# A change to a kernel

A Trainium2 kernel in raw Bass. Each change is traced through the code before it is run; then its result is given, and at the end why.

## The inputs

From the reference program:

~~~python
kernel_name = 'mk_conv_preact_d4_conv_nhwc128_46fb7a'
~~~

The reference program's inputs, by name, type and shape:

~~~text
x: float32 [16, 64, 64, 128]
L0_conv_w_qkv: float32 [128, 384]
L0_conv_w_out: float32 [128, 128]
L0_conv_b_out: float32 [128]
L0_conv_g_ln: float32 [128]
L0_conv_b_ln: float32 [128]
L1_conv_w1: float32 [128, 128, 16, 2]
L1_conv_w2: float32 [128, 128, 16, 2]
L1_conv_ff_w0: float32 [128, 512]
L1_conv_ff_b0: float32 [512]
L1_conv_ff_w1: float32 [512, 128]
L1_conv_ff_b1: float32 [128]
L1_conv_ln_g: float32 [128]
L1_conv_ln_b: float32 [128]
L2_conv_in_proj_w: float32 [512, 128]
L2_conv_conv_w: float32 [256, 1, 3, 3]
L2_conv_conv_b: float32 [256]
L2_conv_x_proj_w: float32 [4, 40, 256]
L2_conv_dt_proj_w: float32 [4, 256, 8]
L2_conv_dt_proj_b: float32 [4, 256]
L2_conv_A_logs: float32 [1024, 16]
L2_conv_Ds: float32 [1024]
L2_conv_norm_g: float32 [256]
L2_conv_norm_b: float32 [256]
L2_conv_out_proj_w: float32 [128, 256]
L3_conv_w1: float32 [4, 32, 32]
L3_conv_dw: float32 [3, 3, 1, 128]
L3_conv_in_proj_w: float32 [256, 128]
L3_conv_conv1d_w: float32 [128, 3]
L3_conv_conv1d_b: float32 [128]
L3_conv_x_proj_w: float32 [24, 128]
L3_conv_dt_proj_w: float32 [128, 8]
L3_conv_dt_proj_b: float32 [128]
L3_conv_A_log: float32 [128, 8]
L3_conv_D_param: float32 [128]
L3_conv_out_proj_w: float32 [128, 128]
L3_conv_gamma: float32 [128]
L3_conv_beta: float32 [128]
L3_conv_w2: float32 [4, 32, 32]
L3_conv_wout: float32 [4, 32, 32]
~~~

## The kernel

This version passes the check below. Parts that the changes do not touch are left out, as marked.

~~~python
import numpy as np
import concourse.bass as bass
from concourse import mybir
from contextlib import ExitStack
LAYERS = 4
P = 128
HW = 64
L = HW * HW
NT = 512
NCH = L // NT
ROWS = NT // HW
PW = HW + 2
MODES = 16
HEADS, DH = 4, 32
KDIR = 4
SN = 16
SN3 = 8
# ... lines 18 to 50 left out
def program(nc, x_in, consts, d, out):
    fp32, bf16 = mybir.dt.float32, mybir.dt.bfloat16
    ALU, ACT, AXX = mybir.AluOpType, mybir.ActivationFunctionType, mybir.AxisListType.X
    MUL, ADD, SUB, MAX = ALU.mult, ALU.add, ALU.subtract, ALU.max
    B = x_in.shape[0]
    ctx = ExitStack()
    with ctx:
# ... lines 58 to 63 left out
        def sample_sem(name):
            s = sem(name)
            persistent.append(s)
            return s
        X = sb("X", L)
        XN = sb("XN", PW * PW)
        BIG1 = sb("BIG1", 2 * L + 8)
        BIG2 = sb("BIG2", 2 * L)
        WORK = sb("WORK", 14848)
        CST = sb("CST", NCONST)
        WK = sb("WK", P); WQV = sb("WQV", 2 * P); WO0 = sb("WO0", P)
        FW0 = sb("FW0", 4 * P); FW1 = sb("FW1", 4 * P)
        WZ2 = sb("WZ2", 2 * P); TAP2 = sb("TAP2", 9 * 2 * P); WO2 = sb("WO2", 2 * P)
        XP2 = sb("XP2", KDIR * 2 * 104); DTW2 = sb("DTW2", KDIR * 2 * P)
        DTB2 = sb("DTB2", KDIR * 2); AN2 = sb("AN2", KDIR * 2 * SN)
        BD1 = sb("BD1", P); TAP3 = sb("TAP3", 9 * P); WU3 = sb("WU3", P); TAPU3 = sb("TAPU3", 3 * P)
        WZ3 = sb("WZ3", P); XP3 = sb("XP3", 104); DTW3 = sb("DTW3", P); DTB3 = sb("DTB3", 1)
        AN3 = sb("AN3", SN3); WO3 = sb("WO3", P); W23 = sb("W23", P); WOUT3 = sb("WOUT3", P)
        SEL = sb("SEL", 32 * P, bf16)
        VEC = sb("VEC", 64)
        SM = sb("SM", 64)
        GST = sb("GST", NCH * 6)
# ... lines 86 to 92 stand in the diff
        EYE = cst["eye"]
        PS = ctx.enter_context(nc.psum_tensor("PS", [P, 8, NT], fp32))
        def bank(i):
            return PS[:, i, :]
        XNF = XN[:, 0:L]
        XN3 = XN[:, :].rearrange("p (h w) -> p h w", w=PW)
        def xn_tap(j, t):
            r, c = ROWS * j + t // 3, t % 3
            return XN3[:, r:r + ROWS, c:c + HW]
        def xn_mid(j):
            return xn_tap(j, 4)
        def ch(j, w=NT):
            return slice(j * w, (j + 1) * w)
        KC = BIG1[:, 0:L]
        KT = BIG1[:, L:2 * L]
        VT = WORK[:, 0:L]
        QT = WORK[:, L:2 * L]
        QC = WORK[:, 2 * L:3 * L]
# ... lines 111 to 113 left out
        T0 = 3 * L
        SQ = [WORK[:, T0 + NT * i:T0 + NT * (i + 1)] for i in range(2)]
        RS = [WORK[:, T0 + NT * i:T0 + NT * (i + 1)] for i in (2, 3)]
        LV = WORK[:, T0 + 4 * NT:T0 + 5 * NT]
        SPEC = BIG2[:, :].rearrange("p (x y r o) -> p x y r o", x=2, y=MODES, r=2)
        HF = BIG1[:, 0:L]
        XT = [WORK[:, NT * i:NT * (i + 1)] for i in range(2)]
        S1 = [a.rearrange("p (y b m) -> p y b m", y=MODES, b=3)
              for a in (BIG1[:, L:L + 3 * 1024], WORK[:, 1024:4096])]
        FS = [WORK[:, L + 2048 * i:L + 2048 * (i + 1)] for i in range(2)]
        FT = [WORK[:, 2 * L + 2048 * i:2 * L + 2048 * (i + 1)] for i in range(2)]
        H1 = [WORK[:, 2048 * i:2048 * (i + 1)] for i in range(2)]
        TB = [sb(f"TB{i}", NT, bf16) for i in range(2)]
        class Scan:
            def __init__(s, tag, halves, states, dirs, at, u0, y0, xp, dtw, dtb, an, hst, d0):
                s.tag, s.halves, s.states, s.dirs = tag, halves, states, dirs
                (s.p_xp, s.p_c1, s.p_r1, s.p_c2, s.p_r2, s.p_c3, s.p_dt, s.p_sp, s.p_cb, s.p_du) = at
                w = halves * NT
                at_col = [0]
                def take(n):
                    at_col[0] += n
                    return WORK[:, at_col[0] - n:at_col[0]]
                s.A = [take(w) for _ in range(2)]
                s.Bq = [take(w) for _ in range(4)]
                s.DT = [take(w) for _ in range(2)]
# ... lines 139 to 145 stand in the diff
                s.split_cast = sample_sem(tag + "_split_cast")
# ... lines 147 to 153 stand in the diff
                s.c_bcast = sample_sem(tag + "_c_bcast")
                s.decay = sample_sem(tag + "_decay")
                s.drive = sample_sem(tag + "_drive")
                s.scanned = sample_sem(tag + "_scanned")
                s.carried = sample_sem(tag + "_carried")
                s.weighed = sample_sem(tag + "_weighed")
                s.summed = sample_sem(tag + "_summed")
                s.y_taken = sample_sem(tag + "_y_taken")
            def cols(s, big, start, k, pos):
                v = big[:, start:start + s.halves * L]
                if k % 2 == 0:
                    return v.rearrange("p (d l) -> p d l", l=L)[:, :, bass.ds(pos * NT, NT)]
                return v.rearrange("p (d h w) -> p d w h", h=HW, w=HW)[:, :, bass.ds(pos * ROWS, ROWS), :]
            def like(s, ap, k):
                if k % 2 == 0:
                    return ap.rearrange("p (d l) -> p d l", l=NT)
                return ap.rearrange("p (d w h) -> p d w h", w=ROWS, h=HW)
# ... lines 171 to 185 stand in the diff
            v = c * per_chunk + (k * NCH * per_chunk + off)
            if isinstance(v, int) and v <= 0:
                return
            e.wait_ge(s, v)
        Z2 = BIG1[:, :2 * L].rearrange("p (d l) -> p d l", l=L)
        Y2 = BIG2[:, :].rearrange("p (d l) -> p d l", l=L)
        Q2 = [WORK[:, 1024 * i:1024 * (i + 1)].rearrange("p (d l) -> p d l", l=NT) for i in range(2)]
        R2 = [WORK[:, 2048 + NT * i:2048 + NT * (i + 1)] for i in range(2)]
        LV2 = WORK[:, 3072:3584]
        X1 = BIG1[:, 0:L + 2]
        X2G = BIG1[:, 0:L]
        U3 = BIG1[:, L + 4:2 * L + 4]
        Y3 = BIG2[:, 0:L]
        Z3 = BIG2[:, L:2 * L]
        weights_in = sem("weights_in"); zeroed = sem("zeroed"); vec_setup = sem("vec_setup")
        act_setup = sem("act_setup"); pe_setup = sem("pe_setup"); vec_ready = sem("vec_ready")
        sample_done = sem("sample_done"); next_sample = sem("next_sample")
        x_loaded = sample_sem("x_loaded"); spec_loaded = sample_sem("spec_loaded"); x_stored = sample_sem("x_stored")
# ... lines 204 to 230 left out
        XP2v = XP2[:, :].rearrange("p (k d c) -> p k d c", k=KDIR, d=2)
        LOADS = [(CST[:, :], consts), (VEC[:, 0:len(names)], d["vecs"]), (WK[:, :], d["wk"]), (WQV[:, :], d["wqv"]),
# ... lines 233 to 235 left out
                 (DTW2[96:96 + RANK, :], d["dtw2"]), (DTB2[:, :], d["dtb2"]), (AN2[:, :], d["al2"]),
                 (TAP3[:, :], d["dw3"].partition_broadcast(P)), (WU3[:, :], d["inpu3"]), (WZ3[:, :], d["inpz3"]),
                 (TAPU3[:, :], d["cw3"].partition_broadcast(P)), (DTW3[96:96 + RANK, :], d["dtw3"]),
                 (DTB3[:, :], d["dtb3"]), (AN3[:, :], d["al3"]), (WO3[:, :], d["wo3"]), (XP3[:, 96:104], d["xdt3"])]
# ... lines 240 to 243 left out
        BLOCKS += [(XP3[:, 32 * r:32 * r + 2 * SN3], d["xbc3"]) for r in range(3)]
        NLOADS = 16 * (len(LOADS) + len(BLOCKS))
        @block.sync
        def _(e):
# ... lines 248 to 253 left out
            with e.Fori(0, B) as b:
                e.dma_start(X[:, :], x_in[bass.ds(b, 1), :, :].rearrange("o p l -> (o p) l")).then_inc(x_loaded, 16)
                e.dma_start(BIG2[:, 0:L], d["spec1"]).then_inc(spec_loaded, 16)
                e.dma_start(BIG2[:, L:2 * L], d["spec2"]).then_inc(spec_loaded, 16)
                e.wait_ge(x_added, NCH * LAYERS)
                e.dma_start(out[bass.ds(b, 1), :, :].rearrange("o p l -> (o p) l"), X[:, :]).then_inc(x_stored, 16)
                e.wait_ge(x_stored, 16)
                e.wait_ge(sample_done, 4)
                for s in persistent + [sample_done]:
                    e.sem_clear(s)
                e.sem_inc(next_sample, 1)
        def meet(e, b):
            e.sem_inc(sample_done, 1)
            e.wait_ge(next_sample, b + 1)
        @block.gpsimd
        def _(e):
            for t in (BD1, W23, WOUT3):
                nc.gpsimd.memset(t[:, :], 0.0).then_inc(zeroed, 1)
# ... lines 272 to 284 stand in the diff
                        after(e, S.b_copied, N, k, c, n + 1)
                        after(e, S.summed, N, k, c, n - 3)
                        q = S.Bq[n % 4].rearrange("p (d l) -> p d l", l=NT)
# ... lines 288 to 295 stand in the diff
                if LAYERS > 2:
                    e.wait_ge(gn_stats, 3)
                    nc.gpsimd.memset(XN3[:, 0, :], 0.0).then_inc(frame_zero, 1)
                    nc.gpsimd.memset(XN3[:, PW - 1, :], 0.0).then_inc(frame_zero, 1)
                    edge = XN[:, PW - 1:PW - 1 + (PW - 1) * PW].rearrange("p (h w) -> p h w", w=PW)[:, :, 0:2]
                    e.wait_ge(frame_zero, 2)
                    nc.gpsimd.memset(edge, 0.0).then_inc(frame_zero, 1)
                    scan(S2)
                    for j in range(NCH):
                        e.wait_ge(y_norm, j + 1)
                        e.wait_ge(z_act, 2 * NCH)
                        nc.gpsimd.tensor_tensor(Y2[:, :, ch(j)], Y2[:, :, ch(j)], Z2[:, :, ch(j)], MUL).then_inc(y_gated, 1)
                if LAYERS > 3:
                    e.wait_ge(y_gated, NCH)
                    e.wait_ge(y_out, NCH)
                    nc.gpsimd.memset(X1[:, 0:2], 0.0).then_inc(pad3, 1)
                    scan(S3)
                    for j in range(NCH):
                        e.wait_ge(S3.y_taken, j + 1)
                        e.wait_ge(z3_act, NCH)
                        nc.gpsimd.tensor_tensor(Y3[:, ch(j)], Y3[:, ch(j)], Z3[:, ch(j)], MUL).then_inc(g3_gated, 1)
# ... lines 317 to 319 left out
        def _(e):
            def mm(o, w, r, start=True, stop=True):
                return nc.tensor.matmul(o, w, r, start=start, stop=stop)
            def group_norm(layer):
                e.wait_ge(gn_stats, layer + 1)
                mm(bank(7)[:, 0:1], cst["grp"], SM[:, 0:1]).then_inc(gn_mean, 1)
                e.wait_ge(gn_var, layer + 1)
                mm(bank(7)[:, 1:2], cst["grp"], SM[:, 4:5]).then_inc(gn_gvar, 1)
# ... lines 328 to 342 left out
            def block0():
# ... lines 344 to 356 left out
                def context(g):
                    e.wait_ge(kT_copied, g + 1)
                    for t in range(4 * g, 4 * g + 4):
                        r = mm(bank(6)[:, 0:P], VT[:, ch(t, P)], KT[:, ch(t, P)], t == 0, t == L // P - 1)
# ... lines 361 to 382 left out
            def block1():
                e.wait_ge(spec_loaded, 32)
                for x in range(2):
# ... lines 386 to 397 left out
                    for g in range(NCH):
# ... lines 399 to 401 left out
                        for i in range(4):
                            t = 4 * g + i
                            tile = XNF[:, ch(t, P)] if x == 0 else XNF[:, t:L:HW // 2]
# ... lines 405 to 442 left out
                    for f in range(4):
                        if j:
                            e.wait_ge((h_reluA, h_reluV)[f // 2], 2 * (j - 1) + f % 2 + 1)
                        mm(bank(4 + f), FW0[:, ch(f, P)], HF[:, ch(j)]).then_inc(h_proj, 1)
                def project(j):
                    if j == 0:
                        hidden(0)
                    if j + 1 < NCH:
                        hidden(j + 1)
                    e.wait_ge(h_reluA, 2 * j + 2)
                    e.wait_ge(h_reluV, 2 * j + 2)
                    for f in range(4):
                        r = mm(bank(j % 2), FW1[:, ch(f, P)], H1[j % 2][:, ch(f)], f == 0, f == 3)
                    return r
                tail(1, project)
            def scan(S):
# ... lines 459 to 465 stand in the diff
                        wt = S.XP[:, 104 * (w * k + h):104 * (w * k + h + 1)]
                        r = mm(S.like(bank(6), k)[0:104, 0] if k % 2 else bank(6)[0:104, :], wt, src[:, h], h == 0, h == w - 1)
                    r.then_inc(S.rows_ready, 1)
# ... lines 469 to 475 stand in the diff
                        .then_inc(S.dt_raw, 1)
                def bcast_b(k, c, par, n):
                    after(e, S.split_cast, 4, k, c, 4)
                    after(e, S.b_copied, N, k, c, n - 1)
                    mm(bank(4 + n % 2), SEL[0:96, ch(n, P)], TB[par][0:96, :]).then_inc(S.b_bcast, 1)
                def bcast_c(k, c, par, n):
# ... lines 482 to 490 stand in the diff
                                f(*nxt, 1 - par, n + ahead - N)
                        after(e, S.weighed, N, k, c, n + 1)
                        if n == 0:
                            after(e, S.y_taken, 1, k, c, 0)
                        for h in range(w):
                            r = mm(bank(h), EYE, S.Bq[n % 4][:, ch(h)], n == 0, n == N - 1)
                        r.then_inc(S.summed, 1)
                        if nxt and n == S.p_xp:
                            rows(*nxt, 1 - par)
                        if nxt and n == S.p_dt:
                            for h in range(w):
                                steps(*nxt, h)
                rows(0, 0, 0)
                for h in range(w):
# ... lines 505 to 512 stand in the diff
                for j in range(NCH):
                    for h in range(2):
                        c = 2 * j + h
                        if c >= 4:
                            e.wait_ge(conv_act, c - 3)
                        for t in range(9):
                            r = mm(bank(c % 4), TAP2[:, 256 * t + P * h:256 * t + P * (h + 1)], xn_tap(j, t), t == 0, t == 8)
                        r.then_inc(conv_done, 1)
                e.wait_ge(conv_act, 2 * NCH)
                scan(S2)
                e.wait_ge(S2.y_taken, KDIR * NCH)
                for j in range(NCH):
                    for h in range(2):
                        c = 2 * j + h
                        if c >= 2:
# ... lines 528 to 554 left out
            def block3():
# ... lines 556 to 562 left out
                for j in range(NCH):
# ... lines 564 to 566 left out
                    for t in range(3):
                        r = mm(bank(2 + j % 2), TAPU3[:, ch(t, P)], X1[:, NT * j + t:NT * j + t + NT], t == 0, t == 2)
                    r.then_inc(u3_proj, 1)
                for j in range(NCH):
                    if j >= 2:
                        e.wait_ge(z3_act, j - 1)
                    mm(bank(4 + j % 2), WZ3[:, :], X1[:, NT * j + 2:NT * j + 2 + NT]).then_inc(z3_proj, 1)
# ... lines 574 to 578 left out
                scan(S3)
# ... lines 580 to 582 left out
                e.wait_ge(S3.y_taken, NCH)
# ... lines 584 to 591 left out
            mm(bank(7)[:, 0:1], cst["cen"], vec["b_out"])
            mm(bank(7)[:, 1:2], cst["cen"], vec["ffb1"]).then_inc(pe_setup, 1)
            e.wait_ge(vec_ready, 1)
            with e.Fori(0, B) as b:
# ... lines 596 to 600 left out
        def _(e):
            chain = [0]
            chain_sem = [act_setup]
            def act(o, i, f, **k):
                return nc.scalar.activation(o, i, f, **k)
# ... lines 606 to 609 left out
            def group_norm(layer):
                e.wait_ge(gn_gvar, layer + 1)
                link(act(SM[:, 6:7], bank(7)[:, 1:2], ACT.Ln, bias=vec["eps"]))
                act(SM[:, 7:8], SM[:, 6:7], ACT.Exp, scale=-0.5).then_inc(gn_rstd, 1)
            def tail(layer, bias):
                base = NCH * layer
                def rstd(j):
# ... lines 617 to 619 left out
                    link(act(LV, bank(2 + j % 2), ACT.Ln, bias=vec["eps"]))
                    if j >= 2:
                        e.wait_ge(x_added, base + j - 1)
                    act(RS[j % 2], LV, ACT.Exp, scale=-0.5).then_inc(t_rstd, 1)
                for j in range(NCH):
# ... lines 625 to 627 left out
                    act(SQ[j % 2], bank(j % 2), ACT.Square, bias=bias).then_inc(t_sq, 1)
# ... lines 629 to 631 left out
            def block0():
# ... lines 633 to 640 left out
                act(KC, KC, ACT.Exp, bias=KMX[:, 9:10], accum_out=KMX[:, 10:11]).then_inc(k_exp, 1)
# ... lines 642 to 647 left out
                tail(0, vec["b_out_c"])
            def block1():
                def spectra(x, q):
# ... lines 651 to 658 left out
                    act(o, ps, ACT.Copy, scale=-1.0).then_inc(f_specn, 1)
# ... lines 660 to 672 left out
                def relu(j):
                    for f in range(2):
# ... lines 675 to 677 left out
                        act(H1[j % 2][:, ch(f)], bank(4 + f), ACT.Relu, bias=vec[f"ffb0_{f}"]).then_inc(h_reluA, 1)
                base = NCH
                def square(j):
# ... lines 681 to 683 left out
                    act(SQ[j % 2], bank(j % 2), ACT.Square, bias=vec["ffb1_c"]).then_inc(t_sq, 1)
                def rstd(j):
# ... lines 686 to 688 left out
                    link(act(LV, bank(2 + j % 2), ACT.Ln, bias=vec["eps"]))
                    if j >= 2:
                        e.wait_ge(x_added, base + j - 1)
                    act(RS[j % 2], LV, ACT.Exp, scale=-0.5).then_inc(t_rstd, 1)
                relu(0)
                for j in range(NCH):
                    if j + 1 < NCH:
                        relu(j + 1)
                    square(j)
                    if j:
                        rstd(j - 1)
                rstd(NCH - 1)
            def scan(S):
                w, N = S.halves, S.states
                def split(k, c, par, part):
                    if part == 0:
                        after(e, S.rows_ready, 1, k, c, 1)
                        after(e, S.b_bcast, N, k, c, -N)
                        after(e, S.c_bcast, N, k, c, -N)
                        act(TB[par][0:96, :], bank(6)[0:96, :], ACT.Copy).then_inc(S.split_cast, 1)
                        act(S.R[96:96 + RANK, :], bank(6)[96:96 + RANK, :], ACT.Copy).then_inc(S.split_cast, 1)
                    else:
# ... lines 711 to 731 stand in the diff
                        elif nxt:
                            copy_b(*nxt, 0)
                        if nxt and n == S.p_c1:
                            split(*nxt, 1 - par, 0)
                        if nxt and n == S.p_c2:
                            split(*nxt, 1 - par, 1)
# ... lines 738 to 744 stand in the diff
                            r = act(S.A[n % 2][:, ch(h)], S.DT[par][:, ch(h)], ACT.Exp, scale=S.AN[:, col:col + 1])
                        r.then_inc(S.decay, 1)
                        if nxt and n == S.p_sp:
                            softplus(*nxt, 0)
                        if nxt and w == 2 and n == S.p_sp + 2:
                            softplus(*nxt, 1)
                split(0, 0, 0, 0)
                split(0, 0, 0, 1)
                split(0, 0, 0, 2)
                for h in range(w):
                    softplus(0, 0, h)
                copy_b(0, 0, 0)
                S.chunks(e, body)
            def exp_and_log():
                e.preload_act_table_set("natural_log_exp_and_others")
            def block2():
                for j in range(NCH):
                    for h in range(2):
                        c = 2 * j + h
                        e.wait_ge(conv_done, c + 1)
                        act(BIG1[:, h * L + j * NT:h * L + (j + 1) * NT], bank(c % 4), ACT.Silu,
                            bias=vec[f"cb{h}"]).then_inc(conv_act, 1)
                exp_and_log()
                e.wait_ge(conv_act, 2 * NCH)
                scan(S2)
                e.wait_ge(S2.du_ready, KDIR * NCH)
# ... lines 771 to 780 left out
                def rstd(j):
# ... lines 782 to 784 left out
                    link(act(LV2, bank(2 + j % 2), ACT.Ln, bias=vec["eps"], scale=0.5))
                    if j >= 2:
                        e.wait_ge(y_norm, j - 1)
                    act(R2[j % 2], LV2, ACT.Exp, scale=-0.5).then_inc(y_rstd, 1)
# ... lines 789 to 793 left out
            def block3():
                for j in range(NCH):
                    e.wait_ge(c3_done, j + 1)
                    act(X1[:, 2 + j * NT:2 + (j + 1) * NT], bank(j % 2), ACT.Silu).then_inc(c3_act, 1)
                for j in range(NCH):
                    e.wait_ge(u3_proj, j + 1)
                    act(U3[:, ch(j)], bank(2 + j % 2), ACT.Silu, bias=vec["cb3"]).then_inc(u3_act, 1)
# ... lines 801 to 807 left out
                scan(S3)
                base = 2 * NCH
                def rstd(j):
# ... lines 811 to 813 left out
                    link(act(LV, bank(2 + j % 2), ACT.Ln, bias=vec["eps"]))
                    if j >= 2:
                        e.wait_ge(g3_fused, j - 1)
                    act(RS[j % 2], LV, ACT.Exp, scale=-0.5).then_inc(t_rstd, 1)
# ... lines 818 to 827 left out
            for t in (AN2, AN3):
                link(act(t[:, :], t[:, :], ACT.Exp))
                link(act(t[:, :], t[:, :], ACT.Copy, scale=-1.0))
            with e.Fori(0, B) as b:
# ... lines 832 to 838 left out
        def _(e):
# ... lines 840 to 846 left out
            def group_norm(layer):
# ... lines 848 to 854 left out
                V.bn_aggr(SM[:, 0:2], GST[:, :]).then_inc(gn_stats, 1)
                e.wait_ge(gn_mean, layer + 1)
                link(V.tensor_copy(SM[:, 5:6], bank(7)[:, 0:1]))
                link(V.tensor_sub(SM[:, 2:3], SM[:, 0:1], SM[:, 5:6]))
                link(V.tensor_tensor(SM[:, 3:4], SM[:, 2:3], SM[:, 2:3], MUL))
                V.tensor_tensor(SM[:, 4:5], SM[:, 3:4], SM[:, 1:2], ADD).then_inc(gn_var, 1)
                e.wait_ge(gn_rstd, layer + 1)
                link(V.tensor_tensor(SM[:, 8:9], SM[:, 5:6], SM[:, 7:8], MUL))
                for h in range(2):
                    o, i = XNF[:, ch(h, L // 2)], X[:, ch(h, L // 2)]
# ... lines 865 to 867 left out
                    V.tensor_scalar(o, i, SM[:, 7:8], SM[:, 8:9], MUL, SUB).then_inc(xn_ready, 1)
            def tail(layer, bias, g, b):
                for j in range(NCH):
                    e.wait_ge(t_rstd, NCH * layer + j + 1)
                    t = RS[j % 2]
                    V.scalar_tensor_tensor(t, bank(j % 2), bias, t, ADD, MUL).then_inc(t_norm, 1)
                    e.wait_ge(t_norm, NCH * layer + j + 1)
                    link(V.tensor_scalar(t, t, g, b, MUL, ADD))
                    V.tensor_tensor(X[:, ch(j)], X[:, ch(j)], t, ADD).then_inc(x_added, 1)
            def block0():
# ... lines 878 to 882 left out
                V.tensor_scalar(KMX[:, 9:10], KMX[:, 8:9], -1.0, None, MUL).then_inc(k_shift, 1)
                for g in range(2 * NCH):
# ... lines 885 to 888 left out
                    V.tensor_tensor(QT[:, ch(g, 256)].rearrange("p (t h d) -> p t h d", t=2, d=DH), q,
                                    m.unsqueeze(3).to_broadcast([P, 2, HEADS, DH]), SUB).then_inc(q_shifted, 1)
                for i in range(4):
# ... lines 892 to 896 left out
                    V.tensor_tensor(q, q, s.unsqueeze(2).to_broadcast([P, 32, DH]), MUL).then_inc(q_norm, 1)
# ... lines 898 to 901 left out
                V.tensor_tensor(CT, bank(6)[:, 0:P], cst["head"], MUL).then_inc(ctx_masked, 1)
# ... lines 903 to 905 left out
                V.tensor_scalar(M2S, bank(6)[:, P:2 * P], KMX[:, 11:12], float(DH) ** -0.5, MUL, MUL).then_inc(m2_ready, 1)
                tail(0, vec["b_out_c"], vec["g0"], vec["b0"])
            def block1():
# ... lines 909 to 931 left out
                for x in range(2):
                    for j in range(NCH):
# ... lines 934 to 936 left out
                        else:
# ... lines 938 to 940 left out
                            V.tensor_tensor(h, h, w3(bank(2 + j % 2), a=ROWS), ADD).then_inc(f_sum, 1)
                def relu(j):
                    for f in range(2, 4):
                        e.wait_ge(h_proj, 4 * j + f + 1)
                        if j >= 2:
                            e.wait_ge(t_proj, NCH + j - 1)
                        V.tensor_scalar(H1[j % 2][:, ch(f)], bank(4 + f), vec[f"ffb0_{f}"], 0.0, ADD, MAX).then_inc(h_reluV, 1)
                relu(0)
                for j in range(NCH):
                    if j + 1 < NCH:
                        relu(j + 1)
                    e.wait_ge(t_rstd, NCH + j + 1)
                    t = RS[j % 2]
                    V.scalar_tensor_tensor(t, bank(j % 2), vec["ffb1_c"], t, ADD, MUL).then_inc(t_norm, 1)
                    e.wait_ge(t_norm, NCH + j + 1)
                    link(V.tensor_scalar(t, t, vec["g1"], vec["b1"], MUL, ADD))
                    V.tensor_tensor(X[:, ch(j)], X[:, ch(j)], t, ADD).then_inc(x_added, 1)
            def scan(S):
                w, N = S.halves, S.states
                def rest(k, c, par, part):
                    after(e, S.split_cast, 4, k, c, 3 if part else 1)
# ... lines 962 to 980 stand in the diff
                    y = S.cols(BIG2, S.y0, k, pos)
                    if k == 0:
                        u = S.cols(BIG1, S.u0, k, pos)
                        for h in range(w):
                            dd = vec[f"Dt{h}" if w == 2 else "Dp3"]
                            r = V.scalar_tensor_tensor(y[:, h], u[:, h], dd, bank(h), MUL, ADD)
                        r.then_inc(S.y_taken, 1)
                    else:
                        if k == 1:
                            after(e, S.y_taken, 1, k, 0, 0)
                        ps = PS[:, 0:w, :]
# ... lines 992 to 1011 stand in the diff
                        if isinstance(c, int) and c == NCH - 1:
# ... lines 1013 to 1040 stand in the diff
                def centre(j):
                    e.wait_ge(y_mean, j + 1)
                    y = Y2[:, :, ch(j)]
                    for h in range(2):
                        r = V.scalar_tensor_tensor(Y2[:, h, ch(j)], bank(j % 2), -0.5, Y2[:, h, ch(j)], MUL, ADD)
                    r.then_inc(y_cent, 1)
                def add(j):
                    e.wait_ge(y_out, j + 1)
                    V.tensor_tensor(X[:, ch(j)], X[:, ch(j)], bank(6 + j % 2), ADD).then_inc(x_added, 1)
                centre(0)
                for j in range(NCH):
                    if j + 1 < NCH:
                        centre(j + 1)
                    e.wait_ge(y_rstd, j + 1)
                    e.wait_ge(y_sq, j + 1)
                    y = Y2[:, :, ch(j)]
                    link(V.tensor_tensor(y, y, R2[j % 2].unsqueeze(1).to_broadcast([P, 2, NT]), MUL))
                    for h in range(2):
                        r = V.tensor_scalar(Y2[:, h, ch(j)], Y2[:, h, ch(j)], vec[f"ng{h}"], vec[f"nb{h}"], MUL, ADD)
# ... lines 1060 to 1063 left out
            def block3():
                scan(S3)
                for j in range(NCH):
                    e.wait_ge(t_rstd, 2 * NCH + j + 1)
                    t = RS[j % 2]
                    V.tensor_tensor(t, bank(j % 2), t, MUL).then_inc(t_norm, 1)
                    e.wait_ge(t_norm, 2 * NCH + j + 1)
                    link(V.tensor_scalar(t, t, vec["gam3"], vec["bet3"], MUL, ADD))
                    e.wait_ge(z3_act, 2 * NCH)
                    V.tensor_tensor(Y3[:, ch(j)], t, X2G[:, ch(j)], MUL).then_inc(g3_fused, 1)
                for j in range(NCH):
                    e.wait_ge(g3_out, j + 1)
                    V.tensor_tensor(X[:, ch(j)], X[:, ch(j)], bank(4 + j % 2), ADD).then_inc(x_added, 1)
            e.wait_ge(weights_in, NLOADS)
            def centre_rows(t):
                link(V.reduce_sum(SM[:, 10:11], t, AXX))
                link(V.tensor_scalar(SM[:, 11:12], SM[:, 10:11], -1.0 / P, None, MUL))
                link(V.tensor_scalar(t, t, SM[:, 11:12], None, ADD))
# ... lines 1082 to 1084 left out
            for h in range(2):
                link(V.tensor_tensor(vec[f"Dt{h}"], vec[f"D{h}"], vec[f"D{h + 2}"], ADD))
                link(V.tensor_tensor(vec[f"Dt{h}"], vec[f"Dt{h}"], vec[f"D{h + 4}"], ADD))
                link(V.tensor_tensor(vec[f"Dt{h}"], vec[f"Dt{h}"], vec[f"D{h + 6}"], ADD))
            for t, wt, n in ((TAP2, BIG1[:, 0:256], 9), (TAP3, BD1[:, :], 9), (TAPU3, WU3[:, :], 3)):
                wide = wt.unsqueeze(1).to_broadcast([P, n, wt.shape[1]])
                link(V.tensor_tensor(w3(t[:, :], a=n), w3(t[:, :], a=n), wide, MUL))
            e.wait_ge(pe_setup, 1)
            link(V.tensor_copy(vec["b_out_c"], bank(7)[:, 0:1]))
            V.tensor_copy(vec["ffb1_c"], bank(7)[:, 1:2]).then_inc(vec_ready, 1)
            e.wait_ge(vec_ready, 1)
            with e.Fori(0, B) as b:
                chain[0], chain_sem[0] = 0, dve_chain
                for layer, run in enumerate((block0, block1, block2, block3)[:LAYERS]):
                    group_norm(layer)
                    run()
                e.wait_ge(x_added, NCH * LAYERS)
                meet(e, b)
def kernel(**inputs):
    import concourse.bacc as _bacc
    from concourse.bass_utils import run_bass_kernel_spmd as _run
    a = {n: np.asarray(v) for n, v in inputs.items()}
    x = a["x"]
    B = x.shape[0]
    col = lambda v: v.reshape(P, 1)
    q, k, v = np.split(a["L0_conv_w_qkv"], 3, axis=1)
    Ds = a["L2_conv_Ds"].reshape(KDIR * 2, P)
    fill = lambda c: np.full((P, 1), c, np.float32)
    cols = [a["L0_conv_b_out"], fill(0), a["L0_conv_g_ln"], a["L0_conv_b_ln"], a["L1_conv_ff_b1"], fill(0),
# ... lines 1114 to 1120 stand in the diff
    halves = lambda w: w.reshape(*w.shape[:-1], 2, P)
    weights = {
        "vecs": np.concatenate([col(c) for c in cols], 1),
        "wk": k, "wqv": np.concatenate([q, v], 1), "wo0": a["L0_conv_w_out"],
        "spec1": a["L1_conv_w1"].transpose(0, 2, 3, 1).reshape(P, -1),
        "spec2": a["L1_conv_w2"].transpose(0, 2, 3, 1).reshape(P, -1),
        "ffw0": a["L1_conv_ff_w0"], "ffw1": a["L1_conv_ff_w1"].reshape(4, P, P).transpose(1, 0, 2),
        "inpx": ip2[:, :2 * P], "inpz": ip2[:, 2 * P:],
        "cw2": a["L2_conv_conv_w"].reshape(2 * P, 9).T.reshape(-1),
        "wo2": a["L2_conv_out_proj_w"].T.reshape(2, P, P).transpose(1, 0, 2).reshape(P, -1),
        "dtw2": a["L2_conv_dt_proj_w"].transpose(2, 0, 1).reshape(RANK, -1),
        "dtb2": a["L2_conv_dt_proj_b"].reshape(KDIR * 2, P).T,
        "al2": a["L2_conv_A_logs"].reshape(KDIR * 2, P, SN).transpose(1, 0, 2).reshape(P, -1),
        "xdt2": xp[..., :RANK], "xbc2": xp[..., RANK:],
        "dw3": a["L3_conv_dw"].reshape(-1), "inpu3": ip3[:, :P], "inpz3": ip3[:, P:],
        "cw3": a["L3_conv_conv1d_w"].T.reshape(-1), "dtw3": a["L3_conv_dt_proj_w"].T,
# ... lines 1137 to 1143 left out
    sources = {"x": x.reshape(B, L, P).transpose(0, 2, 1), "consts": shape_constants(), **weights}
# ... lines 1145 to 1148 left out
    out = nc.dram_tensor("out_0_dram", (B, P, L), mybir.dt.float32, kind="ExternalOutput").ap()
# ... lines 1150 to 1152 left out
~~~

## The check

Each version is built for the chip and then run in the instruction-level simulator with its race detector on. The run must end, and the outputs must be finite and agree with the reference within bounds. A version can fail by a data race, a semaphore race, a deadlock, NaN or inf, wrong values, a read of memory that it has not written, or a refusal by the build. The simulator fills memory that was never written with NaN and refuses most reads of bytes that still belong to an earlier tile. The race detector takes semaphore waits and drains, with what follows from them, as order. Queue order serves between TensorE's matmuls and transposes, except in the row-tile case below; on another engine it does not order a compute instruction's write after an earlier compute instruction's read, whatever the distance. It also counts as data races, when nothing orders them, two engines on one PSUM bank and 32-partition quadrant, reads included; two matmuls from different row tiles of one tiling mode into one bank and quadrant; and two Pool instructions in which different Q7 cores both read or both write the same 16 partitions, the cores being counted from each operand's start partition. A wait on an engine's compute instruction covers its earlier compute instructions. Most reads of SBUF or PSUM bytes last written under another tensor's name are refused, padding included.

## Change 1, to the kernel above

~~~diff
--- before.py
+++ after.py
@@ -86,7 +86,7 @@
         HST2 = sb("HST2", 2 * SN); HST3 = sb("HST3", SN3)
         names = ["b_out", "b_out_c", "g0", "b0", "ffb1", "ffb1_c", "g1", "b1", "ffb0_0", "ffb0_1", "ffb0_2",
                  "ffb0_3", "cb0", "cb1", "ng0", "ng1", "nb0", "nb1", "D0", "D1", "D2", "D3", "D4", "D5", "D6",
-                 "D7", "Dt0", "Dt1", "cb3", "Dp3", "gam3", "bet3", "eps", "one", "eps1", "zero"]
+                 "D7", "Dt0", "Dt1", "cb3", "Dp3", "gam3", "bet3", "eps", "one", "mhalf", "edge"]
         vec = {n: VEC[:, i:i + 1] for i, n in enumerate(names)}
         vcol = {n: i for i, n in enumerate(names)}
         cst = {n: CST[:, a:b] for n, (a, b) in CONST_COLS.items()}
@@ -139,7 +139,7 @@
                 s.DU = [take(w) for _ in range(2)]
                 s.Bs = [take(NT) for _ in range(2)]
                 s.R = take(NT)
-                s.TA, s.E, s.LE, s.RL = (take(NT) for _ in range(4))
+                s.TA, s.E, s.LE, s.RL, s.MK = (take(NT) for _ in range(5))
                 s.u0, s.y0 = u0, y0
                 s.XP, s.DTW, s.DTB, s.AN, s.HST, s.D = xp, dtw, dtb, an, hst, d0
                 s.rows_ready = sample_sem(tag + "_rows_ready")
@@ -147,7 +147,8 @@
                 s.split_rest = sample_sem(tag + "_split_rest")
                 s.dt_raw = sample_sem(tag + "_dt_raw")
                 s.softplus = sample_sem(tag + "_softplus")
-                s.dt_steps = sample_sem(tag + "_dt_steps")
+                s.log_steps = sample_sem(tag + "_log_steps")
+                s.dt_sum = sample_sem(tag + "_dt_sum")
                 s.du_ready = sample_sem(tag + "_du_ready")
                 s.b_bcast = sample_sem(tag + "_b_bcast")
                 s.b_copied = sample_sem(tag + "_b_copied")
@@ -171,15 +172,14 @@
             def position(s, k, c):
                 return c if k < 2 else c * -1 + (NCH - 1)
             def chunks(s, e, body):
-                def pair(k, c, after):
-                    body(k, c, 0, (k, c + 1))
-                    body(k, c + 1, 1, after)
+                def pair(k, c, before, after):
+                    body(k, c, 0, before, (k, c + 1))
+                    body(k, c + 1, 1, (k, c), after)
                 for k in range(s.dirs):
-                    if k == 0:
-                        pair(0, 0, (0, 2))
-                    with e.Fori(1 if k == 0 else 0, NCH // 2 - 1) as i:
-                        pair(k, 2 * i, (k, 2 * i + 2))
-                    pair(k, NCH - 2, (k + 1, 0) if k + 1 < s.dirs else None)
+                    pair(k, 0, (k - 1, NCH - 1) if k else None, (k, 2))
+                    with e.Fori(1, NCH // 2 - 1) as i:
+                        pair(k, 2 * i, (k, 2 * i - 1), (k, 2 * i + 2))
+                    pair(k, NCH - 2, (k, NCH - 3), (k + 1, 0) if k + 1 < s.dirs else None)
         S2 = Scan("s2", 2, SN, KDIR, (2, 3, 4, 5, 6, 7, 8, 9, 10, 13), 0, 0, XP2, DTW2, DTB2, AN2, HST2, None)
         S3 = Scan("s3", 1, SN3, 1, (0, 1, 1, 2, 2, 3, 3, 4, 4, 5), L + 4, 0, XP3, DTW3, DTB3, AN3, HST3, None)
         def after(e, s, per_chunk, k, c, off):
@@ -272,13 +272,17 @@
             nc.gpsimd.memset(XP3[:, 0:96], 0.0).then_inc(zeroed, 1)
             def scan(S):
                 w, N = S.halves, S.states
+                def make_dt(k, c, par, h):
+                    after(e, S.log_steps, 3 * w, k, c, 3 * h + 3)
+                    after(e, S.decay, N, k, c, -N)
+                    nc.gpsimd.tensor_tensor(S.DT[par][:, ch(h)], S.LE, S.RL, ADD).then_inc(S.dt_sum, 1)
                 def make_du(k, c, par):
-                    after(e, S.dt_steps, 4 * w, k, c, 4 * w)
+                    after(e, S.dt_sum, w, k, c, w)
                     after(e, S.drive, N, k, c, -N)
                     pos = S.position(k, c)
                     nc.gpsimd.tensor_tensor(S.like(S.DU[par], k), S.like(S.DT[par], k), S.cols(BIG1, S.u0, k, pos),
                                             MUL).then_inc(S.du_ready, 1)
-                def body(k, c, par, nxt):
+                def body(k, c, par, prv, nxt):
                     for n in range(N):
                         if n == 0:
                             after(e, S.du_ready, 1, k, c, 1)
@@ -288,8 +292,14 @@
                         u = S.DU[par].rearrange("p (d l) -> p d l", l=NT)
                         nc.gpsimd.tensor_tensor(q, u, S.Bs[n % 2].unsqueeze(1).to_broadcast([P, w, NT]),
                                                 MUL).then_inc(S.drive, 1)
+                        if nxt and n == S.p_cb + 1:
+                            make_dt(*nxt, 1 - par, 0)
+                        if nxt and w == 2 and n == S.p_cb + 3:
+                            make_dt(*nxt, 1 - par, 1)
                         if nxt and n == S.p_du:
                             make_du(*nxt, 1 - par)
+                for h in range(w):
+                    make_dt(0, 0, 0, h)
                 make_du(0, 0, 0)
                 S.chunks(e, body)
             with e.Fori(0, B) as b:
@@ -459,7 +469,7 @@
                 w, N = S.halves, S.states
                 def rows(k, c, par):
                     after(e, S.split_rest, 2, k, c, 0)
-                    after(e, S.softplus, 4 * w, k, c, 0)
+                    after(e, S.softplus, 6 * w, k, c, 0)
                     pos = S.position(k, c)
                     src = S.cols(BIG1, S.u0, k, pos)
                     for h in range(w):
@@ -469,7 +479,7 @@
                 def steps(k, c, h):
                     after(e, S.split_cast, 4, k, c, 2)
                     if h == 0:
-                        after(e, S.softplus, 4 * w, k, c, 0)
+                        after(e, S.softplus, 6 * w, k, c, 0)
                     else:
                         after(e, S.split_rest, 2, k, c, 1)
                     mm(bank(7 - h), S.DTW[96:96 + RANK, P * (w * k + h):P * (w * k + h + 1)], S.R[96:96 + RANK, :])\
@@ -482,9 +492,9 @@
                     after(e, S.split_cast, 4, k, c, 4)
                     after(e, S.weighed, N, k, c, n - 1)
                     mm(bank(2 + n % 2), SEL[0:96, ch(N + n, P)], TB[par][0:96, :]).then_inc(S.c_bcast, 1)
-                def body(k, c, par, nxt):
+                def body(k, c, par, prv, nxt):
                     for n in range(N):
-                        for f, ahead in ((bcast_b, 3), (bcast_c, 1)):
+                        for f, ahead in ((bcast_b, 4), (bcast_c, 2)):
                             if n + ahead < N:
                                 f(k, c, par, n + ahead)
                             elif nxt:
@@ -505,8 +515,10 @@
                     steps(0, 0, h)
                 bcast_b(0, 0, 0, 0)
                 bcast_b(0, 0, 0, 1)
+                bcast_c(0, 0, 0, 0)
+                bcast_c(0, 0, 0, 1)
                 bcast_b(0, 0, 0, 2)
-                bcast_c(0, 0, 0, 0)
+                bcast_b(0, 0, 0, 3)
                 S.chunks(e, body)
             def block2():
                 e.wait_ge(frame_zero, 3)
@@ -711,21 +723,23 @@
                         after(e, S.split_rest, 2, k, c, part)
                         act(TB[par][0:96, :], S.R[0:96, :], ACT.Copy).then_inc(S.split_cast, 1)
                 def softplus(k, c, h):
-                    own = lambda i: after(e, S.softplus, 4 * w, k, c, 4 * h + i)
+                    own = lambda i: after(e, S.softplus, 6 * w, k, c, 6 * h + i)
                     bias = S.DTB[:, w * k + h:w * k + h + 1]
                     after(e, S.dt_raw, w, k, c, h + 1)
-                    after(e, S.dt_steps, 4 * w, k, c, 4 * h)
+                    after(e, S.dt_sum, w, k, c, h)
                     act(S.TA, bank(7 - h), ACT.Abs, bias=bias).then_inc(S.softplus, 1)
                     own(1)
                     act(S.E, S.TA, ACT.Exp, scale=-1.0).then_inc(S.softplus, 1)
                     own(2)
+                    act(S.TA, S.E, ACT.Identity, bias=vec["mhalf"], scale=1.0 / 3).then_inc(S.softplus, 1)
+                    act(S.MK, S.E, ACT.Relu, bias=vec["edge"], scale=-1.0).then_inc(S.softplus, 1)
                     act(S.LE, S.E, ACT.Ln, bias=vec["one"]).then_inc(S.softplus, 1)
                     act(S.RL, bank(7 - h), ACT.Relu, bias=bias).then_inc(S.softplus, 1)
                 def copy_b(k, c, n):
                     after(e, S.b_bcast, N, k, c, n + 1)
                     after(e, S.drive, N, k, c, n - 1)
                     act(S.Bs[n % 2], bank(4 + n % 2), ACT.Copy).then_inc(S.b_copied, 1)
-                def body(k, c, par, nxt):
+                def body(k, c, par, prv, nxt):
                     for n in range(N):
                         if n + 1 < N:
                             copy_b(k, c, n + 1)
@@ -738,7 +752,7 @@
                         if nxt and n == S.p_c3:
                             split(*nxt, 1 - par, 2)
                         if n == 0:
-                            after(e, S.dt_steps, 4 * w, k, c, 4 * w)
+                            after(e, S.dt_sum, w, k, c, w)
                         after(e, S.scanned, N, k, c, n - 1)
                         for h in range(w):
                             col = (w * k + h) * N + n
@@ -962,19 +976,15 @@
                     src = bank(6)[0:96, :] if part == 0 else S.R[0:96, :]
                     V.scalar_tensor_tensor(S.R[0:96, :], TB[par][0:96, :], cst["m1" if part == 0 else "m2"][0:96, :],
                                            src, MUL, ADD).then_inc(S.split_rest, 1)
-                def make_dt(k, c, par, h):
-                    own = lambda i: after(e, S.dt_steps, 4 * w, k, c, 4 * h + i)
-                    after(e, S.softplus, 4 * w, k, c, 4 * h + 4)
-                    after(e, S.decay, N, k, c, -N)
-                    V.tensor_scalar(S.TA, S.E, 1.0, -1.0, ADD, ADD).then_inc(S.dt_steps, 1)
+                def log_small(k, c, h):
+                    own = lambda i: after(e, S.log_steps, 3 * w, k, c, 3 * h + i)
+                    after(e, S.softplus, 6 * w, k, c, 6 * h + 6)
+                    V.tensor_tensor(S.TA, S.TA, S.E, MUL).then_inc(S.log_steps, 1)
                     own(1)
-                    V.tensor_tensor(S.TA, S.E, S.TA, SUB).then_inc(S.dt_steps, 1)
+                    V.scalar_tensor_tensor(S.TA, S.TA, 1.0, S.E, ADD, MUL).then_inc(S.log_steps, 1)
                     own(2)
-                    V.tensor_tensor(S.TA, S.TA, S.LE, ADD).then_inc(S.dt_steps, 1)
-                    own(3)
-                    if h == 0:
-                        after(e, S.du_ready, 1, k, c, -1)
-                    V.tensor_tensor(S.DT[par][:, ch(h)], S.TA, S.RL, ADD).then_inc(S.dt_steps, 1)
+                    V.memset(SM[:, 12:13], 0.0)
+                    V.copy_predicated(S.LE, S.MK.bitcast(mybir.dt.uint32), S.TA).then_inc(S.log_steps, 1)
                 def take_y(k, c):
                     after(e, S.summed, N, k, c, N)
                     pos = S.position(k, c)
@@ -992,20 +1002,22 @@
                         if k % 2:
                             ps = ps.rearrange("p d (w h) -> p d w h", h=HW)
                         V.tensor_tensor(y, y, ps, ADD).then_inc(S.y_taken, 1)
-                def body(k, c, par, nxt):
+                def states(k, c, n):
+                    after(e, S.decay, N, k, c, n + 1)
+                    after(e, S.drive, N, k, c, n + 1)
+                    after(e, S.carried, N, k, c, n + 1 - N)
+                    q = S.Bq[n % 4]
+                    for h in range(w):
+                        a, b = S.A[n % 2][:, ch(h)], q[:, ch(h)]
+                        if k >= 2:
+                            a, b = a[:, ::-1], b[:, ::-1]
+                        first = k == 0 and isinstance(c, int) and c == 0
+                        r = V.tensor_tensor_scan(b, a, b, 0.0 if first else S.HST[:, w * n + h:w * n + h + 1], MUL, ADD)
+                    r.then_inc(S.scanned, 1)
+                def body(k, c, par, prv, nxt):
                     rev = k >= 2
                     for n in range(N):
-                        after(e, S.decay, N, k, c, n + 1)
-                        after(e, S.drive, N, k, c, n + 1)
-                        after(e, S.carried, N, k, c, n + 1 - N)
                         q = S.Bq[n % 4]
-                        for h in range(w):
-                            a, b = S.A[n % 2][:, ch(h)], q[:, ch(h)]
-                            if rev:
-                                a, b = a[:, ::-1], b[:, ::-1]
-                            first = k == 0 and isinstance(c, int) and c == 0
-                            r = V.tensor_tensor_scan(b, a, b, 0.0 if first else S.HST[:, w * n + h:w * n + h + 1], MUL, ADD)
-                        r.then_inc(S.scanned, 1)
                         after(e, S.scanned, N, k, c, n + 1)
                         last = 0 if rev else NT - 1
                         ends = q.rearrange("p (d l) -> p d l", l=NT)[:, :, last]
@@ -1013,28 +1025,32 @@
                             V.memset(S.HST[:, w * n:w * n + w], 0.0).then_inc(S.carried, 1)
                         else:
                             V.tensor_copy(S.HST[:, w * n:w * n + w], ends).then_inc(S.carried, 1)
+                        if n + 1 < N:
+                            states(k, c, n + 1)
+                        elif nxt:
+                            states(*nxt, 0)
                         after(e, S.c_bcast, N, k, c, n + 1)
                         after(e, S.carried, N, k, c, n + 1)
                         qv = q.rearrange("p (d l) -> p d l", l=NT)
                         V.tensor_tensor(qv, qv, bank(2 + n % 2).unsqueeze(1).to_broadcast([P, w, NT]), MUL)\
                             .then_inc(S.weighed, 1)
-                        if n == 0 and par == 1:
-                            take_y(k, c - 1)
+                        if n == 0 and prv:
+                            take_y(*prv)
                         if nxt and n == S.p_r1:
                             rest(*nxt, 1 - par, 0)
                         if nxt and n == S.p_r2:
                             rest(*nxt, 1 - par, 1)
                         if nxt and n == S.p_cb:
-                            make_dt(*nxt, 1 - par, 0)
+                            log_small(*nxt, 0)
                         if nxt and w == 2 and n == S.p_cb + 2:
-                            make_dt(*nxt, 1 - par, 1)
-                    if par == 1:
-                        take_y(k, c)
+                            log_small(*nxt, 1)
                 rest(0, 0, 0, 0)
                 rest(0, 0, 0, 1)
                 for h in range(w):
-                    make_dt(0, 0, 0, h)
+                    log_small(0, 0, h)
+                states(0, 0, 0)
                 S.chunks(e, body)
+                take_y(S.dirs - 1, NCH - 1)
             def block2():
                 scan(S2)
                 e.wait_ge(S2.y_taken, KDIR * NCH)
@@ -1114,7 +1130,7 @@
             a["L1_conv_ln_g"], a["L1_conv_ln_b"], *a["L1_conv_ff_b0"].reshape(4, P),
             *a["L2_conv_conv_b"].reshape(2, P), *a["L2_conv_norm_g"].reshape(2, P), *a["L2_conv_norm_b"].reshape(2, P),
             *Ds, fill(0), fill(0), a["L3_conv_conv1d_b"], a["L3_conv_D_param"], a["L3_conv_gamma"], a["L3_conv_beta"],
-            fill(1e-5), fill(1), fill(0), fill(0)]
+            fill(1e-5), fill(1), fill(-0.5), fill(1 / 128)]
     xp = a["L2_conv_x_proj_w"].reshape(KDIR, RANK + 2 * SN, 2, P).transpose(3, 0, 2, 1)
     xp3 = a["L3_conv_x_proj_w"].T
     ip2, ip3 = a["L2_conv_in_proj_w"].T, a["L3_conv_in_proj_w"].T
~~~

### Trace

1. The diff, in order.
- VEC names `eps1`/`zero` become `mhalf`/`edge`.
- A new 512-column buffer `MK` is taken in WORK.
- `dt_steps` is replaced by `log_steps` and `dt_sum`.
- `chunks` passes `prv`, and peels the first pair in every direction.
- Pool gains `make_dt` (LE+RL into DT), at n = p_cb+1 and p_cb+3.
- PE waits use 6*w for `softplus`. The broadcasts run 4 and 2 ahead (banks 4/5 and 2/3), with extra ones in the prologue.
- ACT `softplus` makes six increments, adding Identity into TA and Relu into MK.
- VectorE `make_dt` becomes `log_small`, with a memset of SM[12] and a `copy_predicated`.
- The scan moves into `states`, called one state ahead and before the weighing. `take_y` moves to n == 0 of the next chunk.
- Host columns become -0.5 and 1/128.

2. Space in WORK for S2, w = 1024: A 2048, Bq 4096, DT 2048, DU 2048, Bs 1024, R 512, then five of 512 = 2560. The total is 14336 of 14848 columns, so it fits. S3 uses less.

3. VEC columns: 36 names before and after, and the last four are 1e-5, 1, -0.5, 1/128. The columns are loaded by the VEC load before `weights_in`. Whether an omitted line still uses `vec["zero"]` cannot be seen.

4. Arithmetic. TA = E/3 - 0.5, then TA*E, then (TA+1)*E = E - E²/2 + E³/3. MK = relu(1/128 - E) is nonzero bits exactly for small E, so LE takes the series there. The value is a sound log1p(E).

5. Counts of `softplus` per half: Abs 1, Exp 2, Identity 3, Relu 4, Ln 5, Relu 6. `log_small` waits for 6h+6. `log_steps` gets three increments, the memset none, and Pool waits for 3h+3. They agree.

6. Does ACT overwrite TA, LE or RL too soon? It waits `after(e, S.dt_sum, w, k, c, h)`. For c = 1, h = 1 in S2 this is 3, that is, the half-0 sum is done, and that sum waited for `copy_predicated`. Identity over TA follows `own(2)`, so Exp's read is finished. Closed.

7. Does Pool overwrite DT[par] while its own `make_du` of two chunks before still reads? Queue order does not serve here. Body n == 0 waits `after(e, S.du_ready, 1, k, c, 1)`, which covers the current and earlier `make_du`. ACT's readers are covered by `after(e, S.decay, N, k, c, -N)`. The removed VectorE wait on `du_ready` is therefore replaced.

8. Chunk order: NCH = 8, the pairs start at 0, then i = 1, 2 gives 2 and 4, then 6. For i = 1 `prv` is (k, 1), and it is (k, 5) for pair 6. The final `take_y(S.dirs - 1, NCH - 1)` takes the last chunk. Nothing is skipped.

9. PE broadcast distances. `bcast_c(n+2)` waits weighed count n+1, which the sum at n needs as well. `bcast_b(n+4)` waits b_copied count n+3, so state n+2 must be copied. ACT copies that at the head of its body n+1, after decay n. At n = 2 PE wants the copy of state 4, which ACT issues first in body 3, ahead of anything else there. This alone closes no cycle.

10. The scan placement. VectorE body n now issues carried(n), then `states(k, c, n + 1)`, then the weighing of n. `states` starts with `after(e, S.decay, N, k, c, n + 1)`, in its own n. So VectorE cannot weigh state n before decay n+1 has arrived. Question: does ACT need something that rests on weighed(n) before it issues decay n+1?

11. ACT body n issues copy_b(n+1), then `if nxt and n == S.p_c1: split(*nxt, 1 - par, 0)`, then the other splits, then the decays. `split` part 0 starts with `after(e, S.rows_ready, 1, k, c, 1)`. For S2 the tuple gives p_xp = 2, p_c1 = 3. Decay 3 is thus behind the wait for the next chunk's rows in ACT's queue, which the Trainium skill (PSUM page) states is strict FIFO.

12. Who raises `rows_ready`? PE calls `rows(*nxt, 1 - par)` at `n == S.p_xp`, after `after(e, S.weighed, N, k, c, n + 1)` and the sum matmuls of that n. In chunk (0, 0) n = 2 needs weighed = 3. The prologue's `rows(0, 0, 0)` gives rows_ready = 1, while ACT's split for chunk 1 waits 1*1 + 1 = 2.

13. Run chunk (0, 0). The VectorE prologue does `states(0, 0, 0)` with decay 1 and drive 1. Body 0: carried 1, scan 1 (decay 2), weighed 1. Body 1: carried 2, scan 2 (decay 3), weighed 2. Body 2: carried 3, then `states(0, 0, 3)` waits decay 4. ACT has issued decays 0, 1, 2; in body 3 it does copy_b(4), then waits rows_ready 2. PE at n = 2 has issued its broadcasts and waits weighed 3. The weighing of state 2 is behind VectorE's wait for decay 4.

14. The cycle: VectorE waits for ACT's decay of state 3, ACT waits for PE's rows, and PE waits for VectorE's weighing of state 2. Could Pool release it? Pool increments none of decay, rows_ready or weighed. Could another `rows` call release it? The printed calls are the prologue and p_xp, both counted. In the version before, VectorE weighed state 2 before asking for decay 3, so rows came through. The cycle holds on every schedule.

15. The same in S3: p_xp = 0, p_c1 = 1. `states(…, 1)` needs decay 1, behind a split needing rows issued after weighed 1. The same cycle would stand there.

16. Other places. The memsets of SM[12] are separated by the next `own(1)`, which covers the earlier one. PE's `bank(h)` sum at n = 0 waits `y_taken`, and `take_y` comes after weighed(0), needing only the previous chunk's sums. No fault is found there.

17. Forecast: no race, bad operand or wrong value was found ahead of chunk (0, 0) of S2. The three-engine cycle there is certain, so the expected first failure is a deadlock in the first chunk of the layer-2 scan.

Verdict before the run: it deadlocks (chance of passing: 3 in 100).

### Result

The version deadlocked.

~~~text
DeadlockException: Deadlock detected!
simulate(): machine quiescent with 19 timeline(s) still parked — deadlock:
  Core 0: ACT waits for PE, PE waits for DVE, DVE waits for ACT.
  The program has branches, so an instruction said to be still to come may never run.
  Core 0: ACT is stuck at I-9065 (Activation, kernel.py:617): s2_rows_ready (Sem100) is 1 and must be >= 2. PE I-3444 (Matmult, kernel.py:332) adds 1 on each pass of its loop, and PE is stuck in that loop at I-3487; 23 more instructions would add to it.
  Core 0: PE is stuck at I-3487 (Matmult, kernel.py:332): s2_weighed (Sem115) is 2 and must be >= 3. DVE I-13823 (TensorTensor, kernel.py:1035) adds 1 on each pass of its loop, and DVE is stu
~~~

## Trying a fix

Steps 10 to 14 already name this fault: ACT stands at `s2_rows_ready` 1 of 2, PE at `s2_weighed` 2 of 3, and the message's first line closes the ring from DVE to ACT. Decay n must precede every split of body n, in both scans.

~~~diff
--- before.py
+++ after.py
@@ -746,10 +746,4 @@
                         elif nxt:
                             copy_b(*nxt, 0)
-                        if nxt and n == S.p_c1:
-                            split(*nxt, 1 - par, 0)
-                        if nxt and n == S.p_c2:
-                            split(*nxt, 1 - par, 1)
-                        if nxt and n == S.p_c3:
-                            split(*nxt, 1 - par, 2)
                         if n == 0:
                             after(e, S.dt_sum, w, k, c, w)
@@ -759,4 +753,10 @@
                             r = act(S.A[n % 2][:, ch(h)], S.DT[par][:, ch(h)], ACT.Exp, scale=S.AN[:, col:col + 1])
                         r.then_inc(S.decay, 1)
+                        if nxt and n == S.p_c1:
+                            split(*nxt, 1 - par, 0)
+                        if nxt and n == S.p_c2:
+                            split(*nxt, 1 - par, 1)
+                        if nxt and n == S.p_c3:
+                            split(*nxt, 1 - par, 2)
                         if nxt and n == S.p_sp:
                             softplus(*nxt, 0)
~~~

Decay 3 now precedes the wait for rows, so state 2 is weighed and PE sends them. Splits 1 and 2 likewise follow decays 5 and 7, which `rest` sits behind; S3 works out the same. `copy_b` stays at the head, so the longer PE lead still finds its copies, and no count changes. The remaining risk is a race or wrong value that the early deadlock hid, such as in the new logarithm or its masked copy. Chance of passing: 85 in 100.

The patched version passed the check.

The run confirms that the deadlock is gone and bares no second fault; no chip ran the patched version. The patch cures the order and drops no wait. It gives up splits ahead of the same body's decay. No run tested S3 or the later splits alone. The position tuples of `Scan` are another place to mend. The ring stands not on the "message's first line" but on its first "Core 0" line.

## Why change 1 failed

The deciding rule comes from the code's waits plus the Trainium skill's PSUM page: ScalarE and VectorE queues are strict FIFO, and matmuls keep program order. A wait therefore holds back everything behind it in its queue. Before the change the scan of state n + 1 stood behind the weighing of state n, so that weighing needed no later decay. A chip would hang too (not run).

The trace in hindsight. Steps 10, 11, 12 and 14 decided it, with step 13 but for one clause.

Step 13 is false in "PE at n = 2 has issued its broadcasts": `bcast_c` of state 4 waits for `weighed` 4 - 1 = 3, so PE stops inside the broadcasts. The cycle is unchanged.

Step 16's "No fault is found there" covers only what it lists. The trace missed the cycles at ACT n = 5 (`rest` in VectorE body 4, behind decay 5) and n = 7 (`rest` in body 6, behind decay 7). Neither these nor step 15's S3 cycle was reached by the failing run; the patched version removes them by the same move. Step 3's doubt about `vec["zero"]` is settled: the program was built and ran.

To carry over. When a scan is moved ahead of the weighing in a software pipeline, recheck each hand-over of next-chunk work between in-order queues: the producer's slot must not depend on a step that the consumer issues only behind its wait for that hand-over.
